# A change to a kernel

A Trainium2 kernel in raw Bass for eight cores. Each change is traced through the code before it is run; then its result is given, and at the end why.

## The inputs

From the reference program:

~~~python
kernel_name = 'mk_flamingo_gated_d2_seqx_r4_c56b54'
~~~

The reference program's inputs, by name, type and shape, before any split over the cores:

~~~text
x: float32 [16, 112, 256]
ctx_768: float32 [16, 375, 192]
mask_BxS2_bk0: bool [16, 375]
g_xattn: float32 [2]
g_ffn: float32 [2]
L0_xattn_ln_x_g: float32 [192]
L0_xattn_ln_x_b: float32 [192]
L0_xattn_ln_l_g: float32 [256]
L0_xattn_ln_l_b: float32 [256]
L0_xattn_qn_g: float32 [64]
L0_xattn_kn_g: float32 [64]
L0_xattn_Wq: float32 [256, 256]
L0_xattn_Wkv: float32 [512, 192]
L0_xattn_Wlkv: float32 [512, 256]
L0_xattn_Wo: float32 [256, 256]
L0_xattn_bo: float32 [256]
L0_ffn_gate_query: float32 [16, 256]
L0_ffn_log_temp: float32 []
L0_ffn_w1: float32 [16, 256, 1024]
L0_ffn_b1: float32 [16, 1024]
L0_ffn_w2: float32 [16, 1024, 256]
L0_ffn_b2: float32 [16, 256]
L1_xattn_Wq: float32 [256, 256]
L1_xattn_bq: float32 [256]
L1_xattn_Wk: float32 [192, 256]
L1_xattn_bk: float32 [256]
L1_xattn_Wv: float32 [192, 256]
L1_xattn_bv: float32 [256]
L1_xattn_Wo: float32 [256, 256]
L1_xattn_bo: float32 [256]
L1_ffn_attn_norm_w: float32 [256]
L1_ffn_ffn_norm_w: float32 [256]
L1_ffn_wq: float32 [256, 256]
L1_ffn_wk: float32 [256, 256]
L1_ffn_wv: float32 [256, 256]
L1_ffn_wo: float32 [256, 256]
L1_ffn_router_w: float32 [256, 8]
L1_ffn_w1: float32 [8, 256, 512]
L1_ffn_w3: float32 [8, 256, 512]
L1_ffn_w2: float32 [8, 512, 256]
L1_ffn_freqs_cis: float32 [512, 16]
~~~

## The kernel

This version passes the check below. Parts that the changes do not touch are left out, as marked.

~~~python
from contextlib import ExitStack
import concourse.bass as bass
from concourse import mybir
F32 = mybir.dt.float32
F16 = mybir.dt.float16
U8 = mybir.dt.uint8
ALU = mybir.AluOpType
ACT = mybir.ActivationFunctionType
AX = mybir.AxisListType
CORES = 8
B_ALL = 16
B = B_ALL // CORES
S, D = 112, 256
C, CD = 375, 192
CT, CP = 3, 125
# ... lines 16 to 19 left out
H1, HD1 = 16, 16
PAD = 32
HG = 128 // PAD
E0, F0, CAP = 16, 1024, 64
SINKHORN = 6
E1, F1, TOP = 8, 512, 2
W0 = D * F0 // 128
W1 = 2 * D
RING, PIECES, STAGES = 4, 2, 4
HIGH_BY = ["dve" if e >= 1 and p == 1 else "act" for e in range(E0) for p in range(PIECES)]
EARLY = range(0, PIECES)
# ... lines 31 to 37 stand in the diff
NEG = -1e9
MASKED = 1e30
FAR = 2.0 ** 100
COLS, ROWS = {}, {}
for _name, _n in (("lnx_g", 2), ("lnx_b", 2), ("lnl_g", 2), ("lnl_b", 2),
                  ("bk", DC), ("attn_w", 2), ("ffn_w", 2), ("others", B)):
    COLS[_name] = (sum(n for _, n in COLS.values()), _n)
for _name, _n in (("g_xattn", 2), ("g_ffn", 2), ("qn_g", HD0), ("kn_g", HD0), ("log_temp", 1), ("bo0", D), ("bo1", D),
                  ("bv1", D), ("bq1", D), ("iota", CAP)):
    ROWS[_name] = (sum(n for _, n in ROWS.values()), _n)
NCOLS = sum(n for _, n in COLS.values())
NROWS = sum(n for _, n in ROWS.values())
# ... lines 50 to 56 left out
class Chain:
    def __init__(self, eng, sem, base=0):
        self.eng, self.sem, self.base, self.n = eng, sem, base, 0
    def __call__(self, instruction):
        self.n += 1
        instruction.then_inc(self.sem, 1)
        self.eng.wait_ge(self.sem, self.base + self.n)
# ... lines 64 to 73 left out
        at = COLS[name][0] + c
        return self.cols[0:parts, at:at + n]
    def row(self, name, c=0, n=None, parts=S):
        at, width = ROWS[name]
        return self.rows[0:parts, at + c:at + c + (width - c if n is None else n)]
class Stage:
    def __init__(self, core, name):
        self.core, self.nc, self.name, self.stack = core, core.nc, name, ExitStack()
# ... lines 82 to 90 left out
    def sem(self, name):
        self.core.spent.append(self.nc.alloc_semaphore(name=f"{self.name}_{name}"))
        return self.core.spent[-1]
def after(eng, sem, value):
    if not (isinstance(value, int) and value <= 0):
        eng.wait_ge(sem, value)
def nth(order, what, b, j=0):
# ... lines 98 to 139 left out
def xa0_at(what, b, j=0):
    return nth(XA0_PE, what, b, j)
def l0_xattn_stage(core):
# ... lines 143 to 145 left out
    core.stored = core.stack.enter_context(nc.semaphore("stored"))
    core.x = keep("x_tokens", [S, B, D])
    core.x_sums = keep("x_sums", [S, B, 6])
    core.ident = keep("ident", [128, 128])
    core.cols = keep("cols", [128, NCOLS])
    core.rows = keep("rows", [128, NROWS])
    core.half = keep("minus_half", [128, 64])
    core.identh = keep("ident_half", [128, 128], F16)
    core.gate_query = keep("gate_query", [128, DC, E0])
    core.gate = keep("gate_tanh", [128, 4])
    core.w_staged = keep("w_staged", [128, STAGES, W0])
    core.m_staged = core.w_staged[:, 0:STAGES - 1, :].rearrange("p s w -> p (s w)")\
        .rearrange("p (e n f) -> p e n f", e=M_STAGED, n=3)
    core.m_in = [core.stack.enter_context(nc.semaphore(f"m_in{n}")) for n in range(M_STAGED)]
    core.w_first = core.w0_stack.enter_context(nc.sbuf_tensor("w0_first", [128, RING, 2, W0], F16))
    core.w_second = core.w0_stack.enter_context(nc.sbuf_tensor("w0_second", [128, RING, W0], F32))
    core.ctx = core.w0_stack.enter_context(nc.sbuf_tensor("ctx", [CP, B, CT, CD], F32))
    core.cT1 = core.w0_stack.enter_context(nc.sbuf_tensor("xa1_cT", [CF, B, 2, 2, C], F16))
    core.w1kv = core.w_staged[0:CF, STAGES - 1, 0:2 * W1].rearrange("p (c n) -> p c n", c=2)
    core.w1_hi, core.w1_lo = (core.w_first[0:CF, RING - 1, z, 0:2 * W1].rearrange("p (c n) -> p c n", c=2) for z in range(2))
    with Stage(core, "xa0") as st:
# ... lines 167 to 212 left out
        core.first_in = [st.sem(f"first_in{n}") for n in range(STAGES)]
        core.second_in = [st.sem(f"second_in{n}") for n in range(RING)]
        core.high = {engine: st.sem(f"high_{engine}") for engine in ("act", "dve")}
        core.low = st.sem("low")
        core.w1_in, core.w1_hi_ready, core.w1_lo_ready, core.rT_written, core.rT_hi, core.rT_lo = (
            st.sem(n) for n in "w1_in w1_hi_ready w1_lo_ready rT_written rT_hi rT_lo".split())
        kT_ready = (kT_act, kT_dve)
        pT_ready = {"act": pT_act, "dve": pT_dve}
        at = xa0_at
# ... lines 222 to 233 left out
        def pT_made(b, j):
            by = XA0_PT_BY[j]
# ... lines 236 to 238 left out
        with nc.Block() as block:
            @block.sync
            def _(sp):
                def context(b):
                    sp.dma_start(ctx[:, b, :, :], inp["ctx"][b, :, :].rearrange("(t p) d -> p t d", p=CP))\
                      .then_inc(ctx_in[b], 16)
                context(0)
                sp.dma_start(core.ident[:], inp["ident"]).then_inc(ident_in, 16)
                sp.dma_start(wkv[:], inp["w0kv"].rearrange("(c p) n -> p c n", p=CF)).then_inc(wkv_in, 16)
                context(1)
                sp.dma_start(wl[:], inp["w0l"].rearrange("(c p) n -> p c n", p=128)).then_inc(wl_in, 16)
                sp.dma_start(core.rows[:, GAINS], inp["rows"][:, GAINS].broadcast_to([128, GAINS.stop - GAINS.start]))\
                  .then_inc(gains_in, 16)
                sp.dma_start(masks[:].rearrange("p b c -> p (b c)"), inp["mask"].broadcast_to([S, B * C]))\
                  .then_inc(mask_in, 16)
                sp.dma_start(core.w1kv, inp["w1kv"].rearrange("(c p) n -> p c n", p=CF)).then_inc(core.w1_in, 16)
                load_first(core, sp, 0)
                sp.dma_start(core.rows[:, OTHERS], inp["rows"][:, OTHERS].broadcast_to([128, NROWS - OTHERS.start]))\
                  .then_inc(rows_in, 16)
                sp.dma_start(wo[:], inp["w0o"].rearrange("(c p) n -> p c n", p=128)).then_inc(wo_in, 16)
                sp.dma_start(core.gate_query[:], inp["gate_query"].rearrange("(c p) n -> p c n", p=128))\
                  .then_inc(gate_query_in, 16)
                for e in range(1, STAGES - 1):
                    load_first(core, sp, e)
                for e in range(RING):
                    load_second(core, sp, e)
                sp.wait_ge(gate_query_in, 16)
            @block.gpsimd
            def _(pool):
                pool.memset(core.half[:], -0.5).then_inc(half_ready, 1)
                pool.wait_ge(half_ready, 1)
                def power(out, x, parts, n):
                    pool.tensor_tensor(out, x, core.half[0:parts, 0:n], ALU.pow).then_inc(rstd_ready, 1)
                pool.wait_ge(var_ready, 1)
                power(xrstd[:], xve[:], S, B)
                pool.wait_ge(var_ready, 2)
                power(crstd[:, 0, :], cve[:, 0, :], CP, CT)
                pool.wait_ge(var_ready, 3)
                power(xve2[:], xve2[:], S, B)
                pool.wait_ge(var_ready, 4)
                power(crstd[:, 1, :], cve[:, 1, :], CP, CT)
                pool.wait_ge(core.w1_hi_ready, 1)
                pool.tensor_tensor(core.w1_lo, core.w1kv, core.w1_hi, ALU.subtract).then_inc(core.w1_lo_ready, 1)
                for j in EARLY:
                    split_low(core, pool, j)
            @block.vector
            def _(dve):
# ... lines 286 to 432 left out
            def _(act):
# ... lines 434 to 510 left out
            def _(pe):
# ... lines 512 to 617 left out
def load_second(core, sp, e, used=None):
# ... lines 619 to 624 left out
def split_high(core, eng, j, used=None):
    e, p = divmod(j, PIECES)
    at = slice(p * W0 // PIECES, (p + 1) * W0 // PIECES)
# ... lines 628 to 635 left out
    at = slice(p * W0 // PIECES, (p + 1) * W0 // PIECES)
# ... lines 637 to 647 left out
VW = HD1 + 1
# ... lines 649 to 652 left out
        return core.xa1_stack.enter_context(core.nc.sbuf_tensor(name, shape, dt, side="right"))
    core.q1, core.q2 = (keep(n, [S, B, H1 // HG, HG * DIAGONAL], F16) for n in ("q1", "q2"))
    core.causal_heads, core.ident_scaled = (keep(n, [S, HG * S], F16) for n in ("causal_heads", "ident_scaled"))
class ContextPrep:
# ... lines 657 to 660 left out
        self.core, self.inp = core, core.inp
        core.k1, core.k2 = (keep(n, [128, B, H1 // HG, C], F16) for n in ("k1", "k2"))
        core.v = keep("v", [CP, B, CT, H1, 2 * VW], F16)
        core.xa1_wq, core.xa1_wo = (keep(n, [128, DC, D]) for n in ("xa1_wq", "xa1_wo"))
        self.khi, self.klo = (kept(n, [128, B, DC, C], F16) for n in ("khi", "klo"))
        self.banks = [st.bank(f"front{n}") for n in range(FRONT_BANKS)]
        core.k_moved = st.sem("k_moved")
# ... lines 668 to 679 left out
    def place_keys(self, sp, i):
        first, second = slice(i * PAD, i * PAD + HD1), slice(i * PAD + HD1, (i + 1) * PAD)
        for odd in range(2):
            of = slice((HG * odd + i) * HD1, (HG * odd + i + 1) * HD1)
            for to, at, half in ((self.core.k1, first, self.khi), (self.core.k1, second, self.klo), (self.core.k2, first, self.khi)):
                sp.dma_start(to[at, :, odd:H1 // HG:2, :], half[of, :, :, :]).then_inc(self.core.k_moved, 16)
    def pe(self, pe, event, part=None):
        what, b, j = event
# ... lines 688 to 706 left out
        what, b, j = event
# ... lines 708 to 715 left out
    def dve(self, dve, event):
        what, b, j = event
        n, bank = self.at(*event), self.bank(event)
        if what == "k":
            dve.wait_ge(self.k_hi, n)
            dve.scalar_tensor_tensor(out=self.klo[:, b, j, :], in0=bank[:, 0:C], scalar=self.core.col("bk", j),
                                     in1=self.khi[:, b, j, :], op0=ALU.add, op1=ALU.subtract).then_inc(self.k_lo, 1)
        if what == "v":
            dve.wait_ge(self.v_hi, n)
            dve.tensor_tensor(self.core.v[:, b, j, :, VW:VW + HD1], bank[0:CP, 0:D].rearrange("p (h d) -> p h d", d=HD1),
                              self.core.v[:, b, j, :, 0:HD1], ALU.subtract).then_inc(self.v_lo, 1)
def routing_stage(core, keep):
    nc, inp = core.nc, core.inp
    BE = B * E0
    core.norm_hi = keep("norm_hi", [S, B, D], F16)
    core.norm_lo = keep("norm_lo", [S, B, D], F16)
    core.place = keep("place", [S, BE])
    core.gates = keep("gates", [S, BE])
    core.b1 = keep("b1", [128, E0, F0 // 128])
    core.b2 = keep("b2", [128, E0, D])
    with Stage(core, "route") as st:
        core.biases_in = st.sem("biases_in")
# ... lines 738 to 752 left out
        order = st.sb("order", [BE, S])
# ... lines 754 to 760 left out
        (dve_step, normed, hi_ready, xT_written, xT_act, xT_dve, logits_written, d_ready, e_ready, s_ready, l_ready, t_ready,
         tT_written, um_ready, kernelT_ready, kernel_written, kernel_ready, u_ready, v_ready, vp_written, up_written,
         scaled_ready, affT_written, order_ready, place_written, tscale, var_ready, rstd_ready) = (
            st.sem(n) for n in "dve_step normed hi_ready xT_written xT_act xT_dve logits_written d_ready e_ready s_ready l_ready "
# ... lines 765 to 768 left out
        with nc.Block() as block:
            @block.sync
            def _(sp):
                prep.load(sp)
                sp.dma_start(core.b1[:].rearrange("p e f -> p (e f)"), inp["b1"]).then_inc(core.biases_in, 16)
                sp.dma_start(core.b2[:].rearrange("p e d -> p (e d)"), inp["b2"].broadcast_to([128, E0 * D]))\
                  .then_inc(core.biases_in, 16)
                sp.wait_ge(core.w1_lo_ready, 1)
                for e in range(STAGES - 1, LOADED_EARLY):
                    load_first(core, sp, e)
                sp.wait_ge(prep.rest_in, 32)
            @block.gpsimd
            def _(pool):
                pool.wait_ge(var_ready, 1)
                pool.tensor_tensor(rstd[:], ve[:], core.half[0:S, 0:B], ALU.pow).then_inc(rstd_ready, 1)
                pool.memset(core.k2[:], 1.0).then_inc(prep.k2_filled, 1)
                pool.memset(core.v[:, :, :, :, HD1:VW], 1.0)
                pool.memset(core.v[:, :, :, :, VW + HD1:2 * VW], 0.0)
            @block.vector
            def _(dve):
# ... lines 789 to 795 left out
                for b in range(B):
                    dve.tensor_scalar(xn[:, b, :], core.x[:, b, :], moments[:, b, 0:1], rstd[:, b:b + 1],
                                      ALU.subtract, ALU.mult).then_inc(normed, 1)
# ... lines 799 to 805 left out
                first = by_batch(logits[0:S, 0:BE])
                step(dve.tensor_reduce(m[:], first, AX.X, ALU.max))
                dve.tensor_tensor(by_batch(d[:]), first, widen(m[:], 2, E0), ALU.subtract).then_inc(d_ready, 1)
# ... lines 809 to 811 left out
                dve.scalar_tensor_tensor(out=by_batch(t[:]), in0=by_batch(d[:]), scalar=invt[:], in1=widen(ln[:], 2, E0),
                                         op0=ALU.mult, op1=ALU.subtract).then_inc(t_ready, 1)
# ... lines 814 to 843 left out
                dve.tensor_scalar(order[:], order[:], -1.0, None, ALU.add).then_inc(order_ready, 1)
# ... lines 845 to 851 left out
            def _(act):
                act.activation(invt[:], core.row("log_temp"), ACT.Exp, scale=-1.0).then_inc(tscale, 1)
                prep.act(act, ("k", 0, 0))
                act.wait_ge(xT_written, 1)
                act.activation(xT[:, 0, :], xTb[0], ACT.Copy).then_inc(xT_act, 1)
                prep.act(act, ("k", 0, 1))
                act.wait_ge(tscale, 1)
                act.wait_ge(d_ready, 1)
                act.activation(e[:], d[:], ACT.Exp, scale=invt[:]).then_inc(e_ready, 1)
                act.wait_ge(s_ready, 1)
                act.activation(ln[:], s[:], ACT.Ln).then_inc(l_ready, 1)
                for j in range(CT):
                    prep.act(act, ("v", 0, j))
                act.wait_ge(um_ready, 1)
                act.activation(kernelT[:], tTb, ACT.Exp, bias=um[:], accum_out=us[:]).then_inc(kernelT_ready, 1)
                act.wait_ge(kernel_written, 1)
                act.activation(kernel[:], kernelb, ACT.Copy).then_inc(kernel_ready, 1)
                for event in CTX_EVENTS:
                    if event[1] == 1:
                        prep.act(act, event)
                act.preload_act_table_set("gelu_apprx_tanh_and_others")
            @block.tensor
            def _(pe):
# ... lines 875 to 896 left out
                for i in range(1, SINKHORN):
# ... lines 898 to 900 left out
                    if i > 1:
                        prep.pe(pe, *next(parts))
# ... lines 903 to 908 left out
                    prep.pe(pe, *next(parts))
                prep.pe(pe, ("v", 1, 2))
                pe.wait_ge(order_ready, 1)
# ... lines 912 to 918 stand in the diff
    FC = F0 // 128
    SLOTS = B * CAP
    HALF_F = FC // 2
    def pieces_at(i):
        return [j for j in range(EARLY.stop, E0 * PIECES) if max(j // PIECES - (RING - 2), 0) == i]
    with Stage(core, "ex0") as st:
# ... lines 925 to 943 left out
        with nc.Block() as block:
            @block.sync
            def _(sp):
                for e in range(RING, E0):
                    if e - RING + LOADED_EARLY < E0:
                        load_first(core, sp, e - RING + LOADED_EARLY)
                    load_second(core, sp, e, y_written)
                    if e - RING < HG:
                        core.prep.place_keys(sp, e - RING)
                sp.dma_start(causal[:], core.inp["causal"]).then_inc(causal_in, 16)
                for e in range(*M_LOADS["ex0"]):
                    wait_split(core, sp, E0 - STAGES + e + 1)
                    load_mixture(core, sp, e, e + 1)
                sp.wait_ge(core.k_moved, 16 * HG * 2 * 3)
            @block.gpsimd
            def _(pool):
                for j in range(EARLY.stop, E0 * PIECES):
                    split_low(core, pool, j)
                    if j in ARRAYS_AFTER:
                        pool.memset((core.q1, core.q2)[ARRAYS_AFTER.index(j) // B][:, ARRAYS_AFTER.index(j) % B, :, :], 0.0)
                pool.wait_ge(causal_in, 16)
                pool.tensor_scalar(core.causal_heads[:].rearrange("p (i s) -> p i s", i=HG), widen(causal[:], 1, HG), 0.0,
                                   -MASK_ROOT, ALU.is_lt, ALU.mult)
                pool.tensor_scalar(core.ident_scaled[:].rearrange("p (i s) -> p i s", i=HG), widen(core.identh[0:S, 0:S], 1, HG),
                                   MASK_ROOT, 0.0, ALU.mult, ALU.add)
            @block.vector
            def _(dve):
                place = core.place[:].rearrange("p (b e) -> p e b", e=E0)
                for first, last in ((0, 1), (1, E0)):
                    n = last - first
                    dve.tensor_tensor(pick[:, first:last, :, :],
                                      core.row("iota").unsqueeze(1).unsqueeze(1).broadcast_to([S, n, B, CAP]),
                                      widen(place[:, first:last, :], 3, CAP), ALU.is_equal).then_inc(pick_ready, 1)
# ... lines 977 to 979 left out
                dve.tensor_tensor(gates16[:, :, 1:2], gates, gates16[:, :, 0:1], ALU.subtract).then_inc(const, 1)
# ... lines 981 to 1013 left out
            def _(act):
                def gathered(e):
                    act.wait_ge(gat_written, e + 1)
                    after(act, hid_written, FC * (e - 1))
                    act.activation(xT[:, e % 2, :, :, :].rearrange("p z c s -> p (z c s)"), gat[:], ACT.Copy)\
                       .then_inc(xT_ready, 1)
                gathered(0)
                for j in pieces_at(0):
                    if HIGH_BY[j] == "act":
                        split_high(core, act, j, hid_written)
                act.wait_ge(core.biases_in, 32)
                for i in range(E0 + 1):
                    if i < E0:
                        for f in range(FC):
                            act.wait_ge(hid_written, FC * i + HALF_F * (f // HALF_F + 1))
                            after(act, y_written, i - 1)
                            act.activation(h[:, i % 2, f, :],
                                           hid[(2 * i + f // HALF_F) % 4][:, f % HALF_F * SLOTS:(f % HALF_F + 1) * SLOTS],
                                           ACT.Gelu_apprx_tanh, bias=core.b1[:, i, f:f + 1]).then_inc(h_ready, 1)
                    if i + 1 < E0:
                        gathered(i + 1)
                    for j in pieces_at(i):
                        if i and HIGH_BY[j] == "act":
                            split_high(core, act, j, hid_written)
                    if i >= 1:
                        e = i - 1
                        if e == 0:
                            act.wait_ge(slot_gate_ready, 1)
                        act.wait_ge(yf_ready, e + 1)
                        after(act, sc_written, e - 1)
                        act.activation(y[:, e % 2, 0, :], yf[:, e % 2, :], ACT.Copy, scale=slot_gate[:, e:e + 1])\
                           .then_inc(yhi_ready, 1)
            @block.tensor
            def _(pe):
# ... lines 1048 to 1115 left out
def place_mixture(core, keep, last):
    for e in range(len(core.m_split), last):
        core.m_split.append(keep(f"m_split{e}", [128, 2, 3, 2 * F1], F16))
# ... lines 1119 to 1125 stand in the diff
              .then_inc(core.m_in[e % M_STAGED], 16)
def mixture_high(core, eng, j):
# ... lines 1128 to 1147 stand in the diff
    order = [("cx", 0, 0), ("cx", 1, 0), ("cq", 0, 0), ("cq1T", 0, 0)] + of(0, "cmax", HG, 0) + of(0, "cmax", HG, 1)
    order += [("cq1T", 0, 1)] + of(0, "cmax", HG, 2) + of(0, "cmax", HG, 3) + of(1, "cmax", HG, 0) + [("cq2T", 0, 0)]
    order += of(1, "cmax", HG, 1) + [("cq1T", 0, 2)] + of(1, "cmax", HG, 2) + of(1, "cmax", HG, 3)
    for g in range(len(groups) + 1):
        order += of(g - 1, "clow", CT, 2) + of(g, "cst", CT, 0) + of(g + 2, "cmax", HG, 0) + of(g + 1, "cq2T")
        order += fill.get((g, 0), []) + of(g, "cst", CT, 1) + of(g, "chigh", CT, 0) + of(g + 2, "cmax", HG, 1)
        order += fill.get((g, 1), []) + of(g, "clow", CT, 0) + of(g, "cst", CT, 2) + of(g, "chigh", CT, 1)
# ... lines 1155 to 1175 stand in the diff
                   "cpv": "out", "spv": "out"}
ATTENTION_BANKS.update({what: "mix" for what in ("cx", "cq", "cq1T", "cq2T", "chT", "cwo", "sq1T", "sq2T", "sv", "shT", "swo",
                                                 "shn", "srouter")})
BANK_COUNT = {"score": 2, "top": 2, "out": 1, "mix": 3}
def bank_event(what, b, j):
    if what in ("cwo", "swo"):
        return what, b, 0
    if what == "cpv":
        return what, b, j - j % (H1 // 2)
    if what == "spv":
# ... lines 1186 to 1194 stand in the diff
    W = HG * S
    wq, wo, k1, k2, v = core.xa1_wq, core.xa1_wo, core.k1, core.k2, core.v
    q1, q2, causal_heads, ident_scaled = core.q1, core.q2, core.causal_heads, core.ident_scaled
    core.base = keep("base", [S, B, D])
    core.hT = keep("hT", [128, 2, DC, B * S], F16)
    core.logits = keep("logits", [S, B, E1])
    with Stage(core, "at") as st:
        s_wqk, s_wv = st.sb("s_wqk", [128, DC, 2 * D]), st.sb("s_wv", [128, DC, D])
        s_wo, router = st.sb("s_wo", [128, DC, D]), st.sb("router", [128, DC, E1])
        freqs, cosr, sinr = (st.sb(n, [S, HD1]) for n in ("freqs", "cosr", "sinr"))
        kk, sv = st.sb("kk", [S, B, 2, H1 * PAD], F16), st.sb("sv", [S, B, H1, VW])
# ... lines 1206 to 1245 left out
        def at(what, b, j=0):
            return nth(ATTENTION, what, b, j)
        def bank_of(what, b, j=0):
# ... lines 1249 to 1261 left out
        def lows_made(g, t):
            by = CLOW_BY[g, t]
            return pl_ready[by], [k for k in sorted(CLOW_BY) if CLOW_BY[k] == by].index((g, t)) + 1
        def low(eng, b, j):
            c, t = divmod(j, CT)
            g = NC * b + c
            eng.wait_ge(ph_ready, CT * g + t + 1)
# ... lines 1269 to 1271 left out
        def low_by(b, j):
            return CLOW_BY[NC * b + j // CT, j % CT]
        with nc.Block() as block:
            @block.sync
            def _(sp):
                sp.dma_start(freqs[:], inp["freqs"][0:S, :]).then_inc(freqs_in, 16)
                for dst, src in ((s_wqk, "s_wqk"), (s_wv, "s_wv"), (s_wo, "s_wo"), (router, "router")):
                    sp.dma_start(dst[:], inp[src].rearrange("(c p) n -> p c n", p=128)).then_inc(weights_in, 16)
                load_mixture(core, sp, *M_LOADS["at"])
                sp.wait_ge(weights_in, 16 * 4)
            @block.gpsimd
            def _(pool):
                pool.wait_ge(var_ready, 1)
                pool.tensor_tensor(rstd[:], ve[:], core.half[0:S, 0:B], ALU.pow).then_inc(rstd_ready, 1)
                pool.wait_ge(zeroed, 1)
                pool.wait_ge(q_ready, 1)
# ... lines 1288 to 1308 stand in the diff
                for b in range(B):
                    last = dve.bn_aggr(moments[:, b, :], core.x_sums[:, b, :])
                last.then_inc(stats, 1)
                dve.wait_ge(stats, 1)
# ... lines 1313 to 1318 stand in the diff
                        dve.tensor_scalar(xn[:, b, :], core.x[:, b, :], moments[:, b, 0:1], rstd[:, b:b + 1],
                                          ALU.subtract, ALU.mult).then_inc(normed, 1)
                    if what == "cq":
# ... lines 1322 to 1330 left out
                        dve.tensor_tensor(diagonal(q2, b)[:, :, 0:HD1], by_head(qf[:, b, :]), diagonal(q1, b)[:, :, 0:HD1],
                                          ALU.subtract).then_inc(q_ready, 1)
                    if what == "cq1T":
# ... lines 1334 to 1336 left out
                        dve.tensor_copy(q1T[:, n % 4, :], bank_of("cq1T", b, j)[:].bitcast(F16)[:, 0:W]).then_inc(q1T_ready, 1)
# ... lines 1338 to 1366 left out
                        dve.scalar_tensor_tensor(out=add[:, b, :], in0=bank_of("cwo", b)[0:S, 0:D], scalar=core.gate[0:S, 1:2],
                                                 in1=bo[:], op0=ALU.mult, op1=ALU.add).then_inc(x_updated, 1)
# ... lines 1369 to 1386 left out
                    if what == "sxr":
                        dve.wait_ge(s_power, b + 1)
                        dve.tensor_scalar(xn[:, b, :], core.x[:, b, :], smoments[:, b, 0:1], spower[:, b, 1:2],
                                          ALU.subtract, ALU.mult).then_inc(xr_ready, 1)
                        dve.tensor_scalar(core.base[:, b, :], core.x[:, b, :], smoments[:, b, 0:1], spower[:, b, 0:1],
                                          ALU.subtract, ALU.mult).then_inc(n_ready, 1)
                    if what == "sturn":
# ... lines 1394 to 1399 left out
                        dve.tensor_tensor(by_head(t1[:, b, :]), src, widen(cosr[:], 1, 2 * H1), ALU.mult).then_inc(rot_step, 1)
                        for z in range(2):
                            dve.tensor_tensor(rot[:, :, :, z], src2[:, :, :, 1 - z],
                                              widen(pair(sinr)[:, :, z], 1, 2 * H1), ALU.mult).then_inc(rot_step, 1)
# ... lines 1404 to 1406 left out
                    if what == "shalf":
                        n = at("shalf", b)
                        dve.wait_ge(khi_ready, n)
                        dve.tensor_tensor(k_places(b, 0)[:, :, HD1:PAD], qk[:, b, 1, :, :], k_places(b, 0)[:, :, 0:HD1],
                                          ALU.subtract).then_inc(sk1_ready, 1)
                        dve.wait_ge(sq1_ready, n)
                        dve.wait_ge(q2T_written, at("cq2T", b, NC - 1))
                        dve.tensor_tensor(diagonal(q2, b)[:, :, 0:HD1], qk[:, b, 0, :, :], diagonal(q1, b)[:, :, 0:HD1],
                                          ALU.subtract).then_inc(sq2_ready, 1)
                    if what == "sq1T":
# ... lines 1417 to 1420 left out
                        dve.tensor_copy(q1T[:, n % 4, :], bank_of("sq1T", b, j)[:].bitcast(F16)[:, 0:W]).then_inc(sq1T_ready, 1)
                    if what == "smax":
                        dve.wait_ge(smax_written, at("smax", b, j))
# ... lines 1424 to 1426 left out
                    if what == "sout":
                        n = at("sout", b)
                        o = bank_of("spv", b)[0:S, 0:H1 * VW].rearrange("p (h d) -> p h d", d=VW)
                        dve.wait_ge(spv_written, at("spv", b, NC - 1))
# ... lines 1431 to 1434 left out
                    if what == "swo" and j == DC - 1:
                        n = b + 1
                        dve.wait_ge(swo_written, at("swo", b, j))
                        dve.wait_ge(n_ready, n)
                        dve.tensor_tensor(core.base[:, b, :], core.base[:, b, :], bank_of("swo", b)[0:S, 0:D], ALU.add)\
# ... lines 1440 to 1447 left out
                    if what == "shn":
                        dve.wait_ge(hrr_ready, at("shn", b))
                        dve.tensor_scalar(qf[:, b, :], core.base[:, b, :], hrr[:, b:b + 1], None, ALU.mult).then_inc(hn_ready, 1)
                    if what == "srouter":
                        n = at("srouter", b)
                        dve.wait_ge(hTf_ready, DC * n)
                        hi, lo = (core.hT[:, z, :, b * S:(b + 1) * S] for z in range(2))
                        dve.tensor_copy(hi, hTf[:, b, :, :]).then_inc(hi_ready, 1)
                        dve.wait_ge(hi_ready, n)
# ... lines 1457 to 1462 stand in the diff
                highs = iter(M_PIECES["at"])
                for what, b, j in ATTENTION:
                    if what == "cx":
                        act.wait_ge(xT_written, at("cx", b))
                        act.activation(xT[:, b, :, :].rearrange("p c s -> p (c s)"), bank_of("cx", b)[:, 0:DC * S], ACT.Copy)\
                           .then_inc(xT_ready, 1)
                        if b == B - 1:
                            zero = core.identh[0:S, S:S + 1]
                            act.activation(kk[:].rearrange("p b z n -> p (b z n)"), zero.broadcast_to([S, B * 2 * H1 * PAD]), ACT.Copy)\
# ... lines 1472 to 1483 left out
                    if what == "chT":
                        act.wait_ge(hT_written, at("chT", b, j))
                        act.activation(headsT[:, b, j, :], bank_of("chT", b, j)[:, 0:S], ACT.Copy).then_inc(hT_ready, 1)
                    if what == "sx":
                        act.wait_ge(sxT_written, at("sx", b))
# ... lines 1489 to 1491 left out
                    if what == "shalf":
                        act.wait_ge(rot_ready, at("sturn", b))
                        act.wait_ge(zeroed, 1)
                        act.wait_ge(q1T_written, at("cq1T", b, NC - 1))
# ... lines 1496 to 1499 left out
                    if what == "sv":
                        act.wait_ge(v_written, at("sv", b))
                        act.activation(sv[:, b, :, 0:HD1], by_head(bank_of("sv", b)[0:S, 0:D]), ACT.Copy).then_inc(v_ready, 1)
                    if what == "skT":
                        act.wait_ge(kT_written, at("skT", b, j))
                        act.activation(kT[:, b, j, :, :].rearrange("p c s -> p (c s)"),
                                       bank_of("skT", b, j)[:].bitcast(F16)[:, 0:NC * S], ACT.Copy).then_inc(kT_ready, 1)
# ... lines 1507 to 1519 left out
                    if what == "shT":
                        act.wait_ge(shT_written, at("shT", b, j))
                        act.activation(headsT[:, b, :, :].rearrange("p c s -> p (c s)"), bank_of("shT", b)[:, 0:DC * S], ACT.Copy)\
                           .then_inc(sheadsT_ready, 1)
                    if what == "shn":
                        act.wait_ge(hn_written, at("shn", b))
# ... lines 1526 to 1531 left out
            def _(pe):
# ... lines 1533 to 1538 left out
                def wait_read(what, b, j):
                    if what == "cpv":
                        pe.wait_ge(norm_step, 4 * at("cnorm", b, 2 * j // H1) - 1)
                    elif what == "spv":
                        pe.wait_ge(sheads_ready, at("sout", b))
                    elif what == "cwo":
                        pe.wait_ge(x_updated, at("cwo", b, DC - 1) - 1)
# ... lines 1546 to 1549 left out
                for what, b, j in ATTENTION:
                    if what not in ATTENTION_BANKS:
                        continue
                    bank, order, depth = bank_of(what, b, j), BANK_ORDER[ATTENTION_BANKS[what]], BANK_COUNT[ATTENTION_BANKS[what]]
                    if (what, b, j) in order and order.index((what, b, j)) >= depth:
                        wait_read(*order[order.index((what, b, j)) - depth])
                    if what == "cx":
                        pe.wait_ge(normed, at("cx", b))
# ... lines 1558 to 1560 left out
                    if what == "cq":
                        pe.wait_ge(xT_ready, at("cx", b))
# ... lines 1563 to 1565 left out
                    if what in ("cq1T", "cq2T"):
                        pe.wait_ge(q_ready, at("cq", b))
                        if what == "cq2T":
                            pe.wait_ge(m_ready, at("cmax", b, j * HG + HG - 1))
# ... lines 1570 to 1573 left out
                    if what == "cmax":
                        c, i = j // HG, j % HG
                        pe.wait_ge(q1T_ready, at("cq1T", b, c))
# ... lines 1577 to 1595 left out
                    if what == "chT":
                        pe.wait_ge(heads_ready, at("cnorm", b, j))
                        pe.transpose(bank[:, 0:S], heads[:, b, j * 128:(j + 1) * 128], ids).then_inc(hT_written, 1)
                    if what == "cwo":
                        pe.wait_ge(hT_ready, at("chT", b, j))
                        pe.matmul(bank[0:S, 0:D], headsT[:, b, j, :], wo[:, j, :], start=(j == 0), stop=(j == DC - 1))\
                          .then_inc(wo_written, 1)
                    if what == "sx":
                        pe.wait_ge(xr_ready, at("sx", b))
# ... lines 1605 to 1607 left out
                    if what in ("sqk", "sv"):
                        pe.wait_ge(weights_in, 16 * 4)
                        pe.wait_ge(sxT_ready, DC * at("sx", b))
# ... lines 1611 to 1613 left out
                        last.then_inc(qk_written if what == "sqk" else v_written, 1)
                    if what == "skT":
                        pe.wait_ge((sk1_ready, sk2_ready)[j], at("shalf", b))
# ... lines 1617 to 1620 left out
                    if what in ("sq1T", "sq2T"):
                        pe.wait_ge(sq1_ready, at("shalf", b))
                        if what == "sq2T":
                            pe.wait_ge(sq2_ready, at("shalf", b))
                            pe.wait_ge(sm_ready, at("smax", b, j))
# ... lines 1626 to 1628 left out
                        last.then_inc((sq1T_written, sq2T_written)[what == "sq2T"], 1)
                    if what == "smax":
                        n = at("sq1T", b, j)
                        pe.wait_ge(sq1T_ready, n)
                        pe.wait_ge(kT_ready, at("skT", b, 0))
# ... lines 1634 to 1638 left out
                    if what == "sst":
# ... lines 1640 to 1642 left out
                        pe.wait_ge(kT_ready, at("skT", b, 1))
# ... lines 1644 to 1646 left out
                    if what == "spv":
                        n = at("spv", b, j)
                        pe.wait_ge(sprobs_ready, n)
                        pe.wait_ge(v_ready, at("sv", b))
# ... lines 1651 to 1655 left out
                    if what == "shT":
                        pe.wait_ge(sheads_ready, at("sout", b))
# ... lines 1658 to 1660 left out
                    if what == "swo":
                        pe.wait_ge(sheadsT_ready, at("shT", b))
                        pe.matmul(bank[0:S, 0:D], headsT[:, b, j, :], s_wo[:, j, :], start=(j == 0), stop=(j == DC - 1))\
                          .then_inc(swo_written, 1)
                    if what == "shn":
                        pe.wait_ge(hn_ready, at("shn", b))
# ... lines 1667 to 1669 left out
                    if what == "srouter":
                        pe.wait_ge(hTf_ready, DC * at("shn", b))
# ... lines 1672 to 1675 left out
def experts1_stage(core, keep):
# ... lines 1677 to 1680 left out
    with Stage(core, "ex1") as st:
# ... lines 1682 to 1690 left out
        (u_written, z_written, g_ready, p_ready, hi_ready, lo_ready, y_written, x_updated, dve_step,
         exp_ready, diff_ready) = (st.sem(n) for n in
            "u_written z_written g_ready p_ready hi_ready lo_ready y_written x_updated dve_step "
            "exp_ready diff_ready".split())
        with nc.Block() as block:
            @block.sync
            def _(sp):
                load_mixture(core, sp, *M_LOADS["ex1"])
                for b in range(B):
# ... lines 1700 to 1710 stand in the diff
                def best(n):
                    step(dve.tensor_reduce(mx[:], l2[:], AX.X, ALU.max))
                    step(dve.tensor_tensor(eq[:], l2[:], widen(mx[:], 2, E1), ALU.is_equal))
# ... lines 1714 to 1749 left out
                dve.tensor_tensor(l2[:], core.logits[:], widen(mx[:], 2, E1), ALU.subtract).then_inc(diff_ready, 1)
# ... lines 1751 to 1753 left out
                for e in range(E1):
# ... lines 1755 to 1759 left out
                            best(i % FC)
                    if e == 0:
                        shares()
# ... lines 1763 to 1768 stand in the diff
            def _(act):
                def silu(i):
                    act.wait_ge(u_written, i + 1)
                    after(act, p_ready, i - 1)
                    act.activation(g[:, i % 2, :], ub[i % 2][:, 0:W], ACT.Silu).then_inc(g_ready, 1)
                def high(i):
                    e, f = divmod(i, FC)
                    act.wait_ge(p_ready, i + 1)
                    after(act, y_written, B * (e - 1))
                    act.activation(split[:, e % 2, 0, f, :], p[:, i % 2, :], ACT.Copy).then_inc(hi_ready, 1)
                act.wait_ge(diff_ready, 1)
                act.activation(combine[:], l2[:], ACT.Exp).then_inc(exp_ready, 1)
                highs = iter(M_PIECES["ex1"])
                for i in range(FC * E1):
                    silu(i)
                    if i >= 1:
                        high(i - 1)
                    if i % 2:
                        for j in highs:
                            mixture_high(core, act, j)
                            break
                high(FC * E1 - 1)
            @block.tensor
# ... lines 1792 to 1798 stand in the diff
                        for m, banks, ready, written in ((0, ub, g_ready, u_written), (1, zb, p_ready, z_written)):
                            after(pe, ready, i - 1)
                            for q, (c, a, z) in enumerate(terms):
                                last = pe.matmul(banks[i % 2][:, 0:W],
                                                 core.m_split[e][:, a, m, c * F1 + f * 128:c * F1 + (f + 1) * 128],
# ... lines 1804 to 1810 stand in the diff
                        after(pe, x_updated, B * (e - 2) + b + 1)
                        for q, (f, a, z) in enumerate(terms):
                            last = pe.matmul(yb[(B * e + b) % 4][0:S, 0:D], split[:, e % 2, a, f, b * S:(b + 1) * S],
                                             core.m_split[e][:, z, 2, f * D:(f + 1) * D], start=(q == 0),
                                             stop=(q == len(terms) - 1))
                        last.then_inc(y_written, 1)
                for e in range(E1 + 1):
                    if e < E1:
                        hidden(e)
                    if e >= 1:
                        outputs(e - 1)
def build(nc, inputs, out):
    core = Core(nc, inputs, out)
    with core.stack:
# ... lines 1825 to 1833 left out
        with ExitStack() as kept:
            def keep(name, shape, dt=F32):
                return kept.enter_context(nc.sbuf_tensor(name, shape, dt))
            def signal(name):
# ... lines 1838 to 1844 stand in the diff
            experts1_stage(core, keep)
            core.clear_semaphores()
def kernel(**inputs):
# ... lines 1848 to 1884 left out
    for core in range(CORES):
# ... lines 1886 to 1910 left out
~~~

## The check

Each version is built for the chip and then run in the instruction-level simulator with its race detector on. The run must end, and the outputs must be finite and agree with the reference within bounds. A version can fail by a data race, a semaphore race, a deadlock, NaN or inf, wrong values, a read of memory that it has not written, or a refusal by the build. The simulator fills memory that was never written with NaN and refuses most reads of bytes that still belong to an earlier tile.

## Change 1, to the kernel above

~~~diff
--- before.py
+++ after.py
@@ -31,7 +31,8 @@
 LOADED_EARLY = STAGES + EARLY.stop // PIECES
 M_STAGED = 2
 M_LOADS = {"ex0": (0, M_STAGED), "at": (M_STAGED, 5), "ex1": (5, E1)}
-M_PIECES = {"at": range(0, 3 * 3), "ex1": range(3 * 3, 3 * E1)}
+M_PIECES = {"at": range(0, 3 * 4), "ex1": range(3 * 4, 3 * E1)}
+M_LOW_BY = ["pool" if j < 6 else "dve" for j in range(3 * E1)]
 LN_EPS = 1e-5
 RMS_EPS = 1e-6
 RMS_MIN_SQ = 1e-16
@@ -912,7 +913,6 @@
                 pe.transpose(placeb[0:S, 0:BE], order[:], idr).then_inc(place_written, 1)
                 pe.wait_ge(order_ready, 2)
                 pe.transpose(placeb[0:S, BE:2 * BE], taken[:], idr).then_inc(place_written, 1)
-CHOICE_STEPS = 21
 ARRAYS_AFTER = [13, 17, 21, 25]
 def experts0_stage(core, keep):
     nc = core.nc
@@ -1119,7 +1119,7 @@
 def load_mixture(core, sp, first, last):
     for e in range(first, last):
         if e >= M_STAGED:
-            sp.wait_ge(core.m_low, 3 * (e - M_STAGED + 1))
+            wait_low(core, sp, 3 * (e - M_STAGED + 1))
         for n, name in enumerate(("m_w1", "m_w3", "m_w2")):
             sp.dma_start(core.m_staged[:, e % M_STAGED, n, :].rearrange("p (c f) -> p c f", f=F1 if name != "m_w2" else D),
                          core.inp[name][e, :, :].rearrange("(c p) f -> p c f", p=128))\
@@ -1128,20 +1128,20 @@
     e, n = divmod(j, 3)
     eng.wait_ge(core.m_in[e % M_STAGED], 48 * (e // M_STAGED + 1))
     eng.activation(core.m_split[e][:, 0, n, :], core.m_staged[:, e % M_STAGED, n, :], ACT.Copy).then_inc(core.m_high, 1)
+def wait_low(core, eng, n):
+    for by in ("pool", "dve"):
+        after(eng, core.m_low[by], M_LOW_BY[:n].count(by))
 def mixture_low(core, eng, j):
     e, n = divmod(j, 3)
     eng.wait_ge(core.m_high, j + 1)
     eng.tensor_tensor(core.m_split[e][:, 1, n, :], core.m_staged[:, e % M_STAGED, n, :], core.m_split[e][:, 0, n, :],
-                      ALU.subtract).then_inc(core.m_low, 1)
+                      ALU.subtract).then_inc(core.m_low[M_LOW_BY[j]], 1)
 def attention_order():
     fill = {(0, 0): [("cq", 1, 0)], (2, 3): [("cnorm", 0, 0)], (4, 3): [("cnorm", 0, 1)],
             (5, 0): [("chT", 0, 0), ("chT", 0, 1)], (5, 1): [("cwo", 0, 0), ("cwo", 0, 1)], (5, 2): [("sln", 0, 0), ("turns", 0, 0)],
-            (6, 1): [("sxr", 0, 0)], (6, 3): [("sx", 0, 0), ("cnorm", 1, 0)], (7, 1): [("sqk", 0, 0)],
-            (7, 3): [("sturn", 0, 0), ("chT", 1, 0)],
-            (8, 2): [("shalf", 0, 0)],
-            (8, 3): [("sq1T", 0, 0), ("skT", 0, 0), ("cnorm", 1, 1), ("smax", 0, 0), ("skT", 0, 1), ("sq1T", 0, 1),
-                     ("chT", 1, 1), ("cwo", 1, 0), ("cwo", 1, 1), ("sln", 1, 0), ("smax", 0, 1), ("sv", 0, 0), ("sq2T", 0, 0),
-                     ("sq1T", 0, 2)]}
+            (6, 1): [("sxr", 0, 0)], (6, 3): [("sx", 0, 0), ("cnorm", 1, 0)], (7, 1): [("sqk", 0, 0), ("sv", 0, 0)],
+            (7, 3): [("sturn", 0, 0), ("chT", 1, 0)], (8, 2): [("shalf", 0, 0)],
+            (8, 3): [("sq1T", 0, 0), ("skT", 0, 0), ("cnorm", 1, 1), ("chT", 1, 1), ("cwo", 1, 0), ("cwo", 1, 1)]}
     groups = [(b, c) for b in range(B) for c in range(H1 // HG)]
     def of(g, what, n=1, i=0):
         return [(what, groups[g][0], groups[g][1] * n + i)] if 0 <= g < len(groups) else []
@@ -1155,21 +1155,15 @@
         order += of(g - 1, "cpv", HG, 0) + of(g + 2, "cmax", HG, 2) + of(g, "clow", CT, 1) + of(g - 1, "cpv", HG, 1)
         order += fill.get((g, 2), []) + of(g, "chigh", CT, 2) + of(g + 2, "cmax", HG, 3) + of(g - 1, "cpv", HG, 2)
         order += of(g + 3, "cq1T") + of(g - 1, "cpv", HG, 3) + fill.get((g, 3), [])
-    def first(c, what):
-        return [(what, 0, c)] if 0 <= c < H1 // HG else []
-    def second(c, what):
-        return [(what, 1, c)] if 0 <= c < H1 // HG else []
-    fill = {0: [("sxr", 1, 0)], 1: [("sx", 1, 0)], 2: [("sqk", 1, 0)]}
-    for c in range(H1 // HG):
-        order += first(c, "sst") + first(c + 2, "smax") + first(c + 1, "sq2T") + first(c - 1, "spv") + first(c + 3, "sq1T")
-        order += fill.get(c, [])
-    order += [("sturn", 1, 0), ("spv", 0, 3), ("shalf", 1, 0), ("sout", 0, 0), ("sq1T", 1, 0), ("skT", 1, 0), ("shT", 0, 0),
-              ("smax", 1, 0), ("skT", 1, 1), ("sq1T", 1, 1), ("sv", 1, 0), ("smax", 1, 1), ("sq2T", 1, 0), ("sq1T", 1, 2)]
-    fill = {0: [("swo", 0, 0), ("swo", 0, 1)], 2: [("shn", 0, 0)], 3: [("srouter", 0, 0)],
-            4: [("sout", 1, 0), ("shT", 1, 0), ("swo", 1, 0), ("swo", 1, 1), ("shn", 1, 0), ("srouter", 1, 0)]}
-    for c in range(H1 // HG + 1):
-        order += second(c, "sst") + second(c + 2, "smax") + second(c + 1, "sq2T") + second(c - 1, "spv") + second(c + 3, "sq1T")
-        order += fill.get(c, [])
+    order += [("sln", 1, 0), ("smax", 0, 0), ("sq1T", 0, 1), ("sxr", 1, 0), ("skT", 0, 1), ("sx", 1, 0), ("smax", 0, 1),
+              ("sq2T", 0, 0), ("sq1T", 0, 2), ("sqk", 1, 0), ("sst", 0, 0), ("smax", 0, 2), ("sq2T", 0, 1), ("sv", 1, 0),
+              ("sturn", 1, 0), ("sst", 0, 1), ("sq2T", 0, 2), ("shalf", 1, 0), ("smax", 0, 3), ("sq1T", 0, 3), ("spv", 0, 0),
+              ("sq1T", 1, 0), ("skT", 1, 0), ("sst", 0, 2), ("sq2T", 0, 3), ("smax", 1, 0), ("skT", 1, 1), ("spv", 0, 1),
+              ("sq2T", 1, 0), ("sq1T", 1, 1), ("sst", 0, 3), ("smax", 1, 1), ("spv", 0, 2), ("sst", 1, 0), ("sq2T", 1, 1),
+              ("sq1T", 1, 2), ("smax", 1, 2), ("spv", 0, 3), ("sst", 1, 1), ("sout", 0, 0), ("sq2T", 1, 2), ("sq1T", 1, 3),
+              ("smax", 1, 3), ("shT", 0, 0), ("sst", 1, 2), ("spv", 1, 0), ("swo", 0, 0), ("swo", 0, 1), ("sq2T", 1, 3),
+              ("sst", 1, 3), ("spv", 1, 1), ("shn", 0, 0), ("spv", 1, 2), ("srouter", 0, 0), ("spv", 1, 3), ("sout", 1, 0),
+              ("shT", 1, 0), ("swo", 1, 0), ("swo", 1, 1), ("shn", 1, 0), ("srouter", 1, 0)]
     return order
 ATTENTION = attention_order()
 ATTENTION_BANKS = {"cst": "score", "sx": "score", "skT": "score", "sst": "score", "cmax": "top", "sqk": "top", "smax": "top",
@@ -1186,9 +1180,11 @@
         return what, b, 0
     return what, b, j
 BANK_ORDER = {n: [e for e in ATTENTION if ATTENTION_BANKS.get(e[0]) == n and bank_event(*e) == e] for n in BANK_COUNT}
-M_HIGHS_AFTER = {("cx", 1, 0): 5, ("chigh", 0, 5): 1, ("chigh", 0, 11): 1, ("sq2T", 0, 1): 1, ("sq2T", 0, 2): 1}
-M_LOWS_AFTER = {("cq1T", 0, 0): 4, ("clow", 0, 4): 1, ("clow", 0, 10): 1, ("sxr", 1, 0): 1, ("sturn", 1, 0): 2}
-CLOW_BY = {(g, t): "dve" if t == CT - 1 and g < 6 else "pool" for g in range(B * H1 // HG) for t in range(CT)}
+M_HIGHS_AFTER = {("cx", 1, 0): 5, ("chigh", 0, 5): 1, ("chigh", 0, 11): 1, ("sq2T", 0, 1): 1, ("sq2T", 0, 3): 1,
+                 ("sq2T", 1, 0): 1, ("sq2T", 1, 2): 1, ("sst", 1, 3): 1}
+M_LOWS_AFTER = {"pool": {("cq1T", 0, 0): 4, ("clow", 0, 4): 1, ("clow", 0, 10): 1},
+                "dve": {("sq1T", 0, 3): 2, ("smax", 1, 3): 2, ("sout", 1, 0): 2}}
+CLOW_BY = {(g, t): "dve" if t == CT - 1 and g in (1, 3, 7) else "pool" for g in range(B * H1 // HG) for t in range(CT)}
 def l1_attention_stage(core, keep):
     nc, inp = core.nc, core.inp
     NC = H1 // HG
@@ -1288,21 +1284,17 @@
                 pool.memset(kk[:, :, 1, :].rearrange("p b (h d) -> p b h d", d=PAD)[:, :, :, HD1:HD1 + 1], 1.0)\
                     .then_inc(ones_made, 1)
                 pool.memset(sv[:, :, :, HD1:VW], 1.0).then_inc(ones_made, 1)
-                lows = iter(M_PIECES["at"])
+                lows = iter(j for j in M_PIECES["at"] if M_LOW_BY[j] == "pool")
                 for what, b, j in ATTENTION:
                     if what == "clow" and low_by(b, j) == "pool":
                         low(pool, b, j)
                     if what == "sln":
                         pool.wait_ge(s_var, b + 1)
                         pool.tensor_tensor(spower[:, b, :], spower[:, b, :], core.half[0:S, 0:2], ALU.pow).then_inc(s_power, 1)
-                    if what == "sxr" and b == B - 1:
-                        pool.wait_ge(xr_ready, b + 1)
-                    if what == "sturn" and b == B - 1:
-                        pool.wait_ge(sq2_ready, b + 1)
                     if what == "shn":
                         pool.wait_ge(hss_ready, 2 * b + 2)
                         pool.tensor_tensor(hrr[:, b:b + 1], hss[:, b:b + 1], core.half[0:S, 0:1], ALU.pow).then_inc(hrr_ready, 1)
-                    for n in range(M_LOWS_AFTER.get((what, b, j), 0)):
+                    for n in range(M_LOWS_AFTER["pool"].get((what, b, j), 0)):
                         mixture_low(core, pool, next(lows))
             @block.vector
             def _(dve):
@@ -1313,6 +1305,7 @@
                 dve.tensor_scalar(ve[:], moments[:, :, 1], LN_EPS, None, ALU.add).then_inc(var_ready, 1)
                 dve.tensor_scalar(bq[:], core.row("bq1"), HD1 ** -0.5, None, ALU.mult).then_inc(const, 1)
                 dve.tensor_scalar(bo[:], core.row("bo1"), core.gate[0:S, 1:2], None, ALU.mult).then_inc(const, 1)
+                lows = iter(j for j in M_PIECES["at"] if M_LOW_BY[j] == "dve")
                 for what, b, j in ATTENTION:
                     if what == "cx":
                         dve.wait_ge(rstd_ready, 1)
@@ -1457,6 +1450,8 @@
                         dve.tensor_tensor(lo, hTf[:, b, :, :], hi, ALU.subtract)
                         dve.wait_ge(router_written, n)
                         dve.tensor_copy(core.logits[:, b, :], bank_of("srouter", b)[0:S, 0:E1]).then_inc(router_read, 1)
+                    for n in range(M_LOWS_AFTER["dve"].get((what, b, j), 0)):
+                        mixture_low(core, dve, next(lows))
             @block.scalar
             def _(act):
                 act.preload_act_table_set("natural_log_exp_and_others")
@@ -1700,11 +1695,6 @@
                     sp.wait_ge(x_updated, B * (E1 - 1) + b + 1)
                     sp.dma_start(core.out[b, :, :], core.x[:, b, :]).then_inc(core.stored, 16)
                 sp.wait_ge(core.stored, 16 * B)
-            @block.gpsimd
-            def _(pool):
-                pool.wait_ge(dve_step, CHOICE_STEPS)
-                for j in M_PIECES["ex1"]:
-                    mixture_low(core, pool, j)
             @block.vector
             def _(dve):
                 step = Chain(dve, dve_step)
@@ -1763,6 +1753,8 @@
                     if e == E1 - 1:
                         low(FC * E1 - 1)
                     if e >= 1:
+                        for j in M_PIECES["ex1"][2 * (e - 1):2 * e]:
+                            mixture_low(core, dve, j)
                         update(e - 1)
                 update(E1 - 1)
             @block.scalar
@@ -1792,7 +1784,7 @@
             def _(pe):
                 three = ((0, 0), (0, 1), (1, 0))
                 def hidden(e):
-                    pe.wait_ge(core.m_low, 3 * e + 2)
+                    wait_low(core, pe, 3 * e + 2)
                     for f in range(FC):
                         i = FC * e + f
                         terms = [(c, a, z) for c in range(DC) for a, z in three]
@@ -1804,7 +1796,7 @@
                                                  core.hT[:, z, c, :], start=(q == 0), stop=(q == len(terms) - 1))
                             last.then_inc(written, 1)
                 def outputs(e):
-                    pe.wait_ge(core.m_low, 3 * e + 3)
+                    wait_low(core, pe, 3 * e + 3)
                     pe.wait_ge(lo_ready, FC * (e + 1))
                     terms = [(f, a, z) for f in range(FC) for a, z in three]
                     for b in range(B):
@@ -1838,7 +1830,7 @@
                 return kept.enter_context(nc.semaphore(name))
             core.m_split = []
             place_mixture(core, keep, M_PIECES["at"].stop // 3)
-            core.m_high, core.m_low = signal("m_high"), signal("m_low")
+            core.m_high, core.m_low = signal("m_high"), {by: signal(f"m_low_{by}") for by in ("pool", "dve")}
             with core.xa1_stack:
                 l1_attention_stage(core, keep)
             core.clear_semaphores()
~~~

### Trace

1. Hunks in order.
   - `M_PIECES` moves the border from piece 9 to 12. New `M_LOW_BY` gives j<6 to pool and the rest to dve.
   - `CHOICE_STEPS` goes.
   - `load_mixture` calls `wait_low`, and `mixture_low` increments `core.m_low[M_LOW_BY[j]]`.
   - `attention_order`: `fill` is shortened, and the two loops of the self-attention part become one hand-written list. This moves events on the banks top, score, mix and out, with their waits taken from `at(...)`.
   - `M_HIGHS_AFTER`, `M_LOWS_AFTER` and `CLOW_BY` get new tables.
   - The attention pool block loses two waits (`xr_ready`, `sq2_ready`). The attention vector block gains lows.
   - ex1 loses its gpsimd block. Its vector block gains lows, and its PE block calls `wait_low`.
   - `build` makes `m_low` a dict of two semaphores.

2. Counts of pieces. Pool lows in attention are 4+1+1 = 6, which matches j=0..5. DVE lows are 2+2+2 = 6, which matches j=6..11. Highs are 5+1+1+1+1+1+1+1 = 12. In ex1 the slices `[2*(e-1):2*e]` for e=1..8 would give 16 entries if all ran in full, but the range has 12 members, so e=1..6 take 12..23 and e=7 takes an empty slice. All 24 lows have exactly one owner, and the counts agree.

3. Does `wait_low` name the right values? For n=3 it waits for pool 3 and skips dve, since `after` drops 0. For n=6 it waits for pool 6. For n=9 it waits for pool 6 and dve 3; for n=24, pool 6 and dve 18. Each semaphore has one incrementing engine, so no value can be met by a mixture of producers. Expert 4 overwrites staged slot 0 after n=9, that is after lows 6, 7 and 8. Each low waits for `core.m_high, j + 1`, so the highs have read the slot too. Closed by `eng.wait_ge(core.m_high, j + 1)`.

4. Removed waits. `xr_ready` and `sq2_ready` on pool stood at the events where pool took lows of the old table; pool takes no lows there now, and `sln` still waits for `s_var`. The wait on `CHOICE_STEPS` only delayed the removed pool lows. No printed consumer depended on them.

5. Is the new operand legal? `mixture_low` on dve is a `tensor_tensor` subtract of an SBUF F32 tile and an SBUF F16 tile, both starting at partition 0, so the two-input quadrant hazard in the Trainium skill's VectorE page does not arise.

6. Space. `place_mixture(core, keep, M_PIECES["at"].stop // 3)` now makes 4 tiles in place of 3. One tile is 2·3·1024·2 = 12288 bytes per partition. The attention stage's full allocation is partly left out, so the total cannot be formed, and nothing printed shows an overflow.

7. DVE lows against ACT highs. After `("sq1T", 0, 3)` dve takes j=6,7 and needs `m_high` 8. Piece 7 is cast after `("sq2T", 0, 1)`, earlier in the list. After `("smax", 1, 3)` it takes 8 and 9, cast after `("sq2T", 0, 3)` and `("sq2T", 1, 0)`, both earlier. After `("sout", 1, 0)` it takes 10 and 11; 11 is cast after `("sst", 1, 3)`, also earlier. The loads agree: expert 3 needs pool 6, reached after `("clow", 0, 10)`.

8. The list itself. Every engine walks `for what, b, j in ATTENTION`, so each event may rely only on earlier ones. Banks first. In "top" the tail runs sqk(0), smax(0,0), smax(0,1), sqk(1), smax(0,2), smax(0,3). Depth 2 makes smax(0,1) wait for the reader of sqk(0), which is sturn(0), earlier; and smax(0,3) waits for sturn(1), also earlier. For "out", spv(0,0) follows cnorm(1,1), and spv(1,0) follows sout(0,0). No bank cycle appears here.

9. Probabilities: sst(1,0), sst(1,1) and sst(1,2) all precede spv(1,0). Could that lock if there are two slots for probabilities? ACT might block at sst(1,2), but PE goes on to spv(1,0), which of the probabilities needs only those of sst(1,0), made earlier. The slot count is left out; with either two or three slots this much only delays.

10. Now data order within self-attention. PE at smax runs `n = at("sq1T", b, j)` and `pe.wait_ge(sq1T_ready, n)`. The increment is on dve at the sq1T event: `dve.tensor_copy(q1T[:, n % 4, :], ...).then_inc(sq1T_ready, 1)`, which copies the transpose that PE itself writes at its own sq1T event. So each smax(b,c) must stand after sq1T(b,c).
    - (0,0): sq1T is in fill (8,3), and smax(0,0) follows `("sln", 1, 0)`. Good.
    - (0,1): `("sq1T", 0, 1)` comes before `("smax", 0, 1)`. Good.
    - (0,2): `("sq1T", 0, 2)` comes before `("smax", 0, 2)`. Good.
    - (0,3): the list reads `("shalf", 1, 0), ("smax", 0, 3), ("sq1T", 0, 3), ("spv", 0, 0)`. Here smax comes first.
    - (1,0) to (1,3): sq1T precedes smax each time.

11. Following (0,3) with numbers. The sq1T events in list order are (0,0), (0,1), (0,2), (0,3), (1,0) and so on. `nth` is left out, but its use as a wait target after one increment per event, and in `x_updated, at("cwo", b, DC - 1) - 1`, fits a count from 1, so `at("sq1T", 0, 3)` is 4. When PE reaches smax(0,3) it has issued transposes only for (0,0), (0,1) and (0,2), so `sq1T_ready` can reach at most 3.

12. Can anything else raise it to 4? The printed increment is the one on dve's sq1T branch. DVE meets smax(0,3) before sq1T(0,3) and stops at `dve.wait_ge(smax_written, at("smax", b, j))`, whose increment comes from PE's blocked smax. Even if dve could move on, its copy for (0,3) needs PE's transpose, queued behind the blocked wait on PE's own in-order stream. PE waits on itself through dve. The old loop had no such inversion: it placed `first(c + 3, "sq1T")` at c=0 and `first(c + 2, "smax")` at c=1.

13. Does something earlier fail? ACT and pool do nothing that would release PE, and the first block comes before any ex1 work. The remaining pairs hold: sq2T(0,3) follows smax(0,3), each sst(b,c) follows sq2T(b,c), and skT(0,1) precedes sst(0,0).

14. Weighing. The split of lows over two semaphores holds together, and space is the only open question without printed totals. The inverted pair `("smax", 0, 3), ("sq1T", 0, 3)` stops PE and then dve on every schedule, since no timing lets `sq1T_ready` reach 4. The forecast is a deadlock in the attention stage.

Verdict before the run: it deadlocks (chance of passing: 3 in 100).

### Result

The version deadlocked.

~~~text
DeadlockException: Deadlock detected!
simulate(): machine quiescent with 10 timeline(s) still parked — deadlock:
  Core 0: DVE waits for PE, PE waits for DVE.
  Core 0: DVE is stuck at I-3556 (TensorReduce, kernel.py:1417): at_smax_written (Sem161) is 3 and must be >= 4. PE I-4644 (Matmult, kernel.py:1631) would add 1, but comes 5 instructions after I-4639, where PE is stuck; 4 more instructions would add to it.
  Core 0: PE is stuck at I-4639 (EventSemaphore, just before kernel.py:1629): at_sq1T_ready (Sem160) is 3 and must be >= 4. DVE I-3559 (TensorCopy, kernel.py:1414) would add 1, but comes 2 instructions after I-3556, where DVE is stuck; 4 more instructions would add to it.
  Core 0: PL is stuck at I-3307 (TensorTensor, kernel.py:1296): at_hss_ready (Sem174) is 0 and must be >= 2. DVE I-6179 (ISA, kernel.py:1435) would add 1, but comes 24 instructions after I-3556, where DVE is stuck; 3 more instructions would add to it.
  Core 0: ACT is stuck at I-3841 (Activation, kernel.py:1500): at_kT_written (Sem157) is 2 and must be >= 3. PE I-4670 (Matmult, kernel.py:1614) would add 1, but comes 25 instructions after I-4639, where PE is stuck; 1 more instructio
~~~

## Trying a fix

Step 11 found it. PE at I-4639 needs at_sq1T_ready 4 and has 3; the missing copy is DVE I-3559, behind I-3556, which needs at_smax_written 4 and has 3. The new list puts ("smax", 0, 3) before ("sq1T", 0, 3). The repair swaps them; other batch and chunk pairs stand correctly.

~~~diff
--- before.py
+++ after.py
@@ -1158,5 +1158,5 @@
     order += [("sln", 1, 0), ("smax", 0, 0), ("sq1T", 0, 1), ("sxr", 1, 0), ("skT", 0, 1), ("sx", 1, 0), ("smax", 0, 1),
               ("sq2T", 0, 0), ("sq1T", 0, 2), ("sqk", 1, 0), ("sst", 0, 0), ("smax", 0, 2), ("sq2T", 0, 1), ("sv", 1, 0),
-              ("sturn", 1, 0), ("sst", 0, 1), ("sq2T", 0, 2), ("shalf", 1, 0), ("smax", 0, 3), ("sq1T", 0, 3), ("spv", 0, 0),
+              ("sturn", 1, 0), ("sst", 0, 1), ("sq2T", 0, 2), ("shalf", 1, 0), ("sq1T", 0, 3), ("smax", 0, 3), ("spv", 0, 0),
               ("sq1T", 1, 0), ("skT", 1, 0), ("sst", 0, 2), ("sq2T", 0, 3), ("smax", 1, 0), ("skT", 1, 1), ("spv", 0, 1),
               ("sq2T", 1, 0), ("sq1T", 1, 1), ("sst", 0, 3), ("smax", 1, 1), ("spv", 0, 2), ("sst", 1, 0), ("sq2T", 1, 1),
~~~

With the swap, PE issues the transpose before it reaches smax(0,3), and DVE issues the copy before it reaches smax(0,3). The two events use the banks mix and top, so neither bank order changes. The two DVE lows after sq1T(0,3) need m_high 8, cast after sq2T(0,1), still earlier. The remaining risk is a race or slot conflict later in the new list or in ex1, which the deadlock hid; the printed counts there agree. Chance of passing: 88 in 100.

The patched version passed the check.

The run confirms the repair: with the two events swapped, the version passes the simulated check, though it was not run on a chip. The patch cures the fault, because the wait of PE at `smax(0,3)` now names a copy whose event stands earlier in the list, and DVE no longer has to pass `smax(0,3)` to make it. PE itself may still reach that wait before DVE has made the copy; it then waits until the copy is done. It gives up nothing of the change and adds no wait. The other seven pairs of `sq1T` and `smax` already stood in the right order, so the code shows no second place to mend.

## Why change 1 failed

The rule comes from the code and the message: each engine issues in order, so when two engines wait for each other, neither wait can be met by work that they reach only after those waits. Before the change, the old loop appended `first(c + 3, "sq1T")` one trip ahead of that chunk's `smax`, which kept the pair in order. On a chip the same semaphore waits would hang (not run).

The trace in hindsight. The forecast was right, and steps 10 to 12 decided it.

One detail of step 2 is false: the vector loop is `for e in range(E1)`, so e ends at 7, and full slices for e=1..7 would give 14 entries, not the 16 of e=1..8. The twelve pieces still fall to e=1..6, so the step's count stands.

The first sentence of step 8 is also too wide. The sync block of the attention stage does not walk `ATTENTION`. An event may also rely on what another engine does at the same event, as DVE at smax relies on PE's matmuls at smax.

Step 11 inferred counting from 1, since `nth` is left out; the message's `must be >= 4` settles it. Step 9's slot count for probabilities and step 6's space total rested on left-out lines; the patched version, which differs by the swap alone, shows that neither stops the build or the simulated run.

To carry over. When one hand-written event list replaces generated loops and drives several engines, find for each wait the event whose work makes up the count. If that event stands later in the list than the event that waits, check whether reaching it takes anything that the waiting engine issues only after the wait; if it does, the version deadlocks.
